# A change to a kernel

A Trainium2 kernel in raw Bass. Each change is traced through the code before it is run; then its result is given, and at the end why.

## The inputs

The reference program's inputs, by name, type and shape:

~~~text
x: float32 [8, 56, 128]
ctx_1024: float32 [8, 1500, 128]
L0_xattn_sa_ln_g: float32 [128]
L0_xattn_sa_ln_b: float32 [128]
L0_xattn_sa_in_w: float32 [384, 128]
L0_xattn_sa_in_b: float32 [384]
L0_xattn_sa_out_w: float32 [128, 128]
L0_xattn_sa_out_b: float32 [128]
L0_xattn_ca_q_ln_g: float32 [128]
L0_xattn_ca_q_ln_b: float32 [128]
L0_xattn_ca_kv_ln_g: float32 [128]
L0_xattn_ca_kv_ln_b: float32 [128]
L0_xattn_ca_in_w: float32 [384, 128]
L0_xattn_ca_in_b: float32 [384]
L0_xattn_ca_out_w: float32 [128, 128]
L0_xattn_ca_out_b: float32 [128]
L0_xattn_moe_ln_g: float32 [128]
L0_xattn_moe_ln_b: float32 [128]
L0_xattn_router_w: float32 [8, 128]
L0_xattn_router_b: float32 [8]
L0_xattn_e_fc1_w: float32 [8, 512, 128]
L0_xattn_e_fc1_b: float32 [8, 512]
L0_xattn_e_fc2_w: float32 [8, 128, 512]
L0_xattn_e_fc2_b: float32 [8, 128]
L1_xattn_Wq: float32 [128, 128]
L1_xattn_bq: float32 [128]
L1_xattn_Wk: float32 [128, 128]
L1_xattn_bk: float32 [128]
L1_xattn_Wv: float32 [128, 128]
L1_xattn_bv: float32 [128]
L1_xattn_Wo: float32 [128, 128]
L1_xattn_bo: float32 [128]
L1_xattn_ln_gamma: float32 [128]
L1_xattn_ln_beta: float32 [128]
~~~

## The kernel

This version passes the check below. Parts that the changes do not touch are left out, as marked.

~~~python
from contextlib import ExitStack
import numpy as np
import concourse.bass as bass
from concourse import mybir
ALU = mybir.AluOpType
ACT = mybir.ActivationFunctionType
AX = mybir.AxisListType
F32 = mybir.dt.float32
BF16 = mybir.dt.bfloat16
B, L, D, T = 8, 56, 128, 1500
H, DH = 16, 8
E, DFF = 8, 512
EPS = 1e-5
N = B * L
TT, TP = 4, 112
PAIRS = H // 2
# ... lines 17 to 19 left out
TERMS = len(K_PART)
# ... lines 21 to 23 left out
PC = 2 * L
KC = 125
NCH = T // KC
STEPS = NCH
HSTEP = STEPS // 2
TPAD = KC * (NCH - 1) + 128
THIRD = T // 3
CPT = NCH // 3
VW = 9
VCOLS = 160
SCALE = float(DH) ** -0.5
TILES = PAIRS * 3
CPE = DFF // D
FC1_AHEAD = 2
PTB = 4
WB = 3
N_LN = 5
RB0, TRI0 = 3 * D, 3 * D + E
K_STEP, BACK_STEP, V_STEP, FORTH_STEP, CTX_STEP = 0, 3, 4, 7, STEPS - 3
Q2_STEP, Q1_STEP = 1, 10
START_TILES = 18
def spread_tiles(own, per):
    tiles = [(0, j) for j in range(TILES - own, TILES)] + [(1, j) for j in range(TILES)]
    assert sum(per) == len(tiles)
    return [tiles[sum(per[:k]):sum(per[:k + 1])] for k in range(STEPS)]
STEP_TILES = spread_tiles(0, (3, 3, 3, 2, 2, 2, 2, 2, 1, 1, 2, 1))
OWN_MX_STEP, NEXT_MX_STEP = 1, 6
FIRST_TILES = spread_tiles(TILES - START_TILES, (3, 3, 3, 3, 2, 2, 3, 3, 2, 2, 2, 2))
FIRST_OWN_MX_STEP, FIRST_NEXT_MX_STEP = 3, 8
SA_STEPS = B + 4
SA_PIECES = {1: (("t", 0, 0), ("t", 0, 1)), 2: (("t", 0, 2),), 3: (("k", 0, 0),), 4: (("k", 0, 1),),
             5: (("k", 0, 2),), 7: (("t", 1, 0),), 8: (("t", 1, 1),), 9: (("t", 1, 2),)}
class Unit:
    def __init__(self, s, it, c):
        self.s, self.it, self.c = s, it, c
        self.par = c % 2
# ... lines 60 to 62 left out
    def exists(self):
        return self.it is not None or 0 <= self.c < B
    def first(self):
        return self.it is None and self.c == 0
    def tiles(self, k):
        if not (self + 1).exists():
# ... lines 69 to 72 left out
    def count(self, per, off):
        base = (B * self.s + self.c) * per + off
        return base if self.it is None else self.it * (2 * per) + base
# ... lines 76 to 78 left out
    def par_count(self, per, off):
        base = (B // 2 * self.s + self.c // 2) * per + off
        return base if self.it is None else self.it * per + base
def wait(eng, sem, value):
    if not isinstance(value, int) or value > 0:
        eng.wait_ge(sem, value)
def run_windows(s, window):
    for u in range(B):
        window(Unit(s, None, u))
def build_kernel(nc, x_in, ctx_in, ctxT_in, watt_in, vec_in, rows_in, rwT_in, w1T_in, w2T_in, b2_in,
                 ident_in, mask_in, out):
    with ExitStack() as ctx:
        def sb(name, shape, dt=F32):
            return ctx.enter_context(nc.sbuf_tensor(name, shape, dt))
        def sem(name):
            return ctx.enter_context(nc.semaphore(name))
        ST = ctx.enter_context(nc.psum_tensor("ST", [128, 2, 2, 512], F32))
        SM = ctx.enter_context(nc.psum_tensor("SM", [128, 2, 512], F32))
# ... lines 97 to 102 stand in the diff
        vec = sb("vec", [128, 3 * WB + 2 * N_LN + E * CPE])
        rows = sb("rows", [TP, 3 * D + E + E * E])
        watt = sb("watt", [128, 3, 4, 128])
        rwT = sb("rwT", [128, E])
        b2 = sb("b2", [E, 128])
        xt = sb("xt", [TP, TT, D])
        xn = sb("xn", [TP, TT, D])
        hT = sb("hT", [128, N])
        xstat = sb("xstat", [TP, TT, 6])
        xmv = sb("xmv", [TP, TT, 2])
# ... lines 113 to 115 left out
        euler = sb("euler", [TP, TT, E])
# ... lines 117 to 122 left out
        qst = [sb(f"qst{i}", [KROWS, PAIRS, PC], BF16) for i in range(2)]
# ... lines 124 to 134 left out
        PT = sb("PT", [128, PTB, 2, 4 * PC])
        po = sb("po", [128, 2 * PC])
        on = sb("on", [L, 2, H, DH])
        rden = sb("rden", [L, H])
        attnT = sb("attnT", [128, N])
        mxp = sb("mxp", [PC, PAIRS, 3])
        nmx = sb("nmx", [PC, 4])
        mparts = sb("mparts", [PC, MROWS, 4], BF16)
        mrow = sb("mrow", [MROWS * 4, 2, PC], BF16)
        mask = sb("mask", [128, H + 2])
        member = sb("member", [SROWS, 2])
        q_sa, k_sa = qf, qr
        qbd = sb("qbd", [128, 2, H, L])
        p_sa = sb("p_sa", [PC, 2, PAIRS, L])
        vaug_sa = sb("vaug_sa", [L, B, VCOLS])
        nmx_sa = sb("nmx_sa", [PC, PAIRS])
# ... lines 151 to 155 left out
        lg = sb("lg", [TP, TT, E])
        cmp = qbd[0:TP].rearrange("p s h q -> p (s h q)")[:, 0:2 * TT * E * E].rearrange(
            "p (s t e f) -> p s t e f", s=2, t=TT, e=E)
        rank = sb("rank", [TP, TT, E])
        top = sb("top", [TP, 3, TT])
        gates = sb("gates", [TP, TT, E])
        gT = sb("gT", [E, N])
        moe = sb("moe", [128, 4 * DFF + CPE * N])
        w1s = [moe[:, DFF * i:DFF * (i + 1)] for i in range(2)]
        w2s = [moe[:, DFF * (2 + i):DFF * (3 + i)].rearrange("f (c d) -> f c d", d=D) for i in range(2)]
        h1 = moe[:, 4 * DFF:].rearrange("f (c n) -> f c n", c=CPE)
        K_BANKS = (ST[:, 0, 0], ST[:, 0, 1], MI)
        def tile_bank(j, banks):
            if j % banks < banks - 2:
                return ST[0:PC, 1, j % banks, 0:THIRD]
            return SM[0:PC, j % 2, 0:THIRD]
# ... lines 172 to 175 left out
        def bias_v(layer):
            return vec[:, WB * layer + 2:WB * layer + 3]
        def ln_vec(n, which):
            at = 3 * WB + 2 * n + which
            return vec[:, at:at + 1]
        LN_SA, LN_CAQ, LN_CAKV, LN_MOE, LN_L1 = range(N_LN)
        X_LN = (LN_SA, LN_CAQ, LN_MOE, LN_L1)
        B1_AT = 3 * WB + 2 * N_LN
        ld_mask, ld_rows, ld_member = sem("ld_mask"), sem("ld_rows"), sem("ld_member")
# ... lines 185 to 191 stand in the diff
            sem("xstat_ready"), sem("xmv_ready"), sem("xvar_ready"), sem("xrstd_ready"), sem("xn_ready"))
        lnt_full, hT_ready, qp_full, qf_ready, q1_ready, qr_ready, q2_ready, q3_ready = (
            sem("lnt_full"), sem("hT_ready"), sem("qp_full"), sem("qf_ready"), sem("q1_ready"),
            sem("qr_ready"), sem("q2_ready"), sem("q3_ready"))
        qall_loaded = sem("qall_loaded")
        op_full, x_added = sem("op_full"), sem("x_added")
        sa_qp_full, sa_q, sa_kp_full, sa_k, sa_qbd, sa_vp_full, sa_v_evac, sa_sm_full, sa_max, sa_sub = (
            sem("sa_qp_full"), sem("sa_q"), sem("sa_kp_full"), sem("sa_k"), sem("sa_qbd"), sem("sa_vp_full"),
            sem("sa_v_evac"), sem("sa_sm_full"), sem("sa_max"), sem("sa_sub"))
        sa_exp, sa_tp_full, sa_pt, sa_pv, sa_po, sa_pot, sa_rden, sa_norm, sa_ont, sa_att = (
            sem("sa_exp"), sem("sa_tp_full"), sem("sa_pt"), sem("sa_pv"), sem("sa_po"), sem("sa_pot"),
            sem("sa_rden"), sem("sa_norm"), sem("sa_ont"), sem("sa_att"))
        wabs_ready, gam_full, gam_ready, thr_ready, tern1, tern2, tern3, wq_ready = (
            sem("wabs_ready"), sem("gam_full"), sem("gam_ready"), sem("thr_ready"), sem("tern1"), sem("tern2"),
            sem("tern3"), sem("wq_ready"))
        cstat_ready, cmv_ready, cvar_ready, crstd_ready, cn_ready = (
            sem("cstat_ready"), sem("cmv_ready"), sem("cvar_ready"), sem("crstd_ready"), sem("cn_ready"))
        xt_full, xt_evac, kp_full, k_evac, kr_done, k2_done, k3_done, vp_full, v_evac = (
            sem("xt_full"), sem("xt_evac"), sem("kp_full"), sem("k_evac"), sem("kr_done"), sem("k2_done"),
            sem("k3_done"), sem("vp_full"), sem("v_evac"))
        kst_loaded = [[sem(f"kst_loaded{h}{p}") for p in range(2)] for h in range(2)]
        qst_ready, sm_full, sm_red, nmx_ready, m1_ready, mparts_ready, mx_full, mx_evac = (
            sem("qst_ready"), sem("sm_full"), sem("sm_red"), sem("nmx_ready"), sem("m1_ready"),
            sem("mparts_ready"), sem("mx_full"), sem("mx_evac"))
        q_placed = [[sem(f"q_placed{h}{p}") for p in range(2)] for h in range(2)]
        shift_loaded = [[sem(f"shift_loaded{h}{p}") for p in range(2)] for h in range(2)]
        st_full, exp_done, pv_done, po_evac, pot_full, rden_ready, norm_done, ont_full, ont_evac = (
            sem("st_full"), sem("exp_done"), sem("pv_done"), sem("po_evac"), sem("pot_full"),
            sem("rden_ready"), sem("norm_done"), sem("ont_full"), sem("ont_evac"))
        rt_full, lg_ready, cmp_ready, rank_ready, gexp_in, gexp_done, gate_step, gates_ready = (
            sem("rt_full"), sem("lg_ready"), sem("cmp_ready"), sem("rank_ready"),
            sem("gexp_in"), sem("gexp_done"), sem("gate_step"), sem("gates_ready"))
        gt_full, gT_ready, b2_full, b2_added = sem("gt_full"), sem("gT_ready"), sem("b2_full"), sem("b2_added")
        fc1_full, gelu_done, fc2_step, expert_added = (
            sem("fc1_full"), sem("gelu_done"), sem("fc2_step"), sem("expert_added"))
        stored = sem("stored")
        block = ctx.enter_context(nc.Block())
        @block.sync
        def _(sp):
            sp.dma_start(xt[:], x_in.rearrange("(t p) d -> p t d", p=TP)).then_inc(ld_x, 16)
            sp.dma_start(ident[:], ident_in).then_inc(ld_x, 16)
            sp.dma_start(vec[:], vec_in).then_inc(ld_vec, 16)
            sp.dma_start(watt[:], watt_in.rearrange("l w i o -> i l w o")).then_inc(ld_w, 16)
            def load_ctx(n):
                if n.it is not None or n.c >= 2:
                    sp.wait_ge(xt_full, (n + -2).count(3, 3))
                src = ctx_in[bass.ds(n.u, 1)].rearrange("a (p c) d -> (a p) c d", c=NCH)
                sp.dma_start(cx[n.par][:], src).then_inc(ld_ctx[n.par], 16)
            def load_xT(n):
                sp.wait_ge(vp_full, (n + -2).count(3, 3))
                src = ctxT_in[bass.ds(n.u, 1)].rearrange("a d t -> (a d) t")
                sp.dma_start(xT[n.par][:], src).then_inc(ld_xT[n.par], 16)
            sp.dma_start(mask[:], mask_in).then_inc(ld_mask, 16)
            load_ctx(Unit(0, None, 0))
            load_ctx(Unit(0, None, 1))
            sp.dma_start(rows[:], rows_in.partition_broadcast(TP)).then_inc(ld_rows, 16)
            sp.dma_start(rwT[:], rwT_in).then_inc(ld_rows, 16)
            sp.dma_start(b2[:], b2_in).then_inc(ld_rows, 16)
# ... lines 250 to 258 stand in the diff
                    for t in range(TERMS):
                        if Q_PART[t] == part:
                            sp.dma_start(qall[t:SROWS:TERMS], qsplit[:, part, :]).then_inc(qall_loaded, 16)
            sp.wait_ge(padded, 1)
            for stack in kst:
                width = stack.shape[2]
                sp.dma_start(stack[SROWS:KROWS], ones_rows[:, 0:width].unsqueeze(1).broadcast_to(
                    [MROWS, PAIRS, width])).then_inc(ld_ones, 16)
            def restack(n, half):
                split = n.count(3, 3) if n.it is None else sp.to_reg(n.count(3, 3))
                if n.s or n.it is not None or n.c >= 2:
                    sp.wait_ge(st_full, (n + -2).count(STEPS, HSTEP * (half + 1)))
                sp.wait_ge(k3_done, split)
                for t in range(TERMS):
                    sp.dma_start(kst[n.par][t:SROWS:TERMS, 4 * half:4 * half + 4, 0:T],
                                 ksplit[n.par][64 * half:64 * half + 64, K_PART[t], :]
                                 ).then_inc(kst_loaded[half][n.par], 16)
            def place(n, half):
                if n.c == 1:
                    sp.wait_ge(qall_loaded, 16 * TERMS * (n.s + 1))
                if n.s or n.c >= 2:
                    sp.wait_ge(st_full, (n + -2).count(STEPS, HSTEP * (half + 1)))
                pairs = slice(4 * half, 4 * half + 4)
                for hh in range(2):
                    rows_of = slice(hh * DH * TERMS, (hh + 1) * DH * TERMS)
                    sp.dma_start(qst[n.par][rows_of, pairs, L * hh:L * (hh + 1)],
                                 qall[rows_of, pairs, L * n.c:L * (n.c + 1)]).then_inc(q_placed[half][n.par], 16)
            def shift(n, half):
                sp.wait_ge(mx_evac, n.count(2, half + 1))
                sp.dma_start(qst[n.par][SROWS:KROWS, 4 * half:4 * half + 4, :], mrow[:, half, :]
                             ).then_inc(shift_loaded[half][n.par], 16)
            def window(n):
                if n.s == 0 and (n + 4).exists():
                    load_ctx(n + 4)
                if (n + 1).exists():
                    place(n + 1, 1)
                    restack(n + 1, 1)
                shift(n, 1)
                if (n + 2).exists():
                    place(n + 2, 0)
                    restack(n + 2, 0)
                if (n + 1).exists():
                    shift(n + 1, 0)
# ... lines 302 to 308 stand in the diff
            restack(u0, 0)
            restack(u0, 1)
            load_qall(0)
            shift(u0, 0)
            place(u1, 0)
            restack(u1, 0)
            run_windows(0, window)
# ... lines 316 to 331 stand in the diff
            place(v0 + 1, 0)
            restack(v0 + 1, 0)
            run_windows(1, window)
            sp.wait_ge(x_added, 3)
            sp.dma_start(out.rearrange("(t p) d -> p t d", p=TP), xt[:]).then_inc(stored, 16)
            sp.wait_ge(stored, 16)
        @block.gpsimd
        def _(pool):
            nc.gpsimd.memset(half_neg[:], -0.5)
# ... lines 341 to 348 left out
            def spread_q(b):
                pool.wait_ge(sa_q, 1)
                wait(pool, sa_sm_full, b - 1)
                nc.gpsimd.tensor_tensor(
                    qbd[:, b % 2], q_sa[:, L * b:L * (b + 1)].unsqueeze(1).broadcast_to([128, H, L]),
                    mask[:, 0:H].unsqueeze(2).broadcast_to([128, H, L]), ALU.mult).then_inc(sa_qbd, 1)
# ... lines 355 to 380 left out
            def k_parts(n, ln_unit, between=None):
                k_rest(n, 0)
                k_rest(n, 1)
                if between is not None:
                    between()
                k_third_part(n, 0)
                k_rest(n, 2)
                k_third_part(n, 1)
                k_third_part(n, 2)
                if ln_unit is not None:
                    ctx_rstd(ln_unit)
            def window(n):
                if (n + 2).exists():
                    k_parts(n + 2, None)
                if n.s == 0 and (n + 3).exists():
                    ctx_normalise(n + 3)
                if n.s == 0 and (n + 4).exists():
# ... lines 398 to 400 left out
            u0, u1 = Unit(0, None, 0), Unit(0, None, 1)
# ... lines 402 to 404 left out
            for i in range(SA_STEPS):
                if i + 2 < B:
                    spread_q(i + 2)
                if i == 0:
                    ctx_rstd(u0)
                if i == 3:
                    ctx_rstd(u1)
                if i == 8:
                    ctx_rstd(u0 + 2)
                for kind, unit, third in SA_PIECES.get(i - 1, ()):
                    if kind == "k":
                        k_rest(u0, third)
                for kind, unit, third in SA_PIECES.get(i - 3, ()):
# ... lines 418 to 425 stand in the diff
            k_parts(v0, None, gates_exp)
            token_rstd(3)
            k_parts(v0 + 1, None)
            run_windows(1, window)
        @block.scalar
        def _(act):
            def evac_sa_v():
                for i in range(2):
                    act.wait_ge(sa_vp_full, i + 1)
                    if i == 0:
                        act.wait_ge(v_ones, 1)
                    dst = vaug_sa[:, 4 * i:4 * i + 4, 0:H * VW].rearrange("k b (h c) -> k b h c", c=VW)[:, :, :, 0:DH]
                    nc.scalar.activation(dst, ST[0:L, 0, i].rearrange("k (b h c) -> k b h c", b=4, c=DH),
                                         ACT.Copy).then_inc(sa_v_evac, 1)
            def evac_xT(n, thirds=range(3)):
                for i in thirds:
# ... lines 442 to 444 left out
                    nc.scalar.activation(xT[n.par][:, THIRD * i:THIRD * (i + 1)], MI[:, 0:THIRD], ACT.Identity,
                                         bias=ln_vec(LN_CAKV, 1), scale=ln_vec(LN_CAKV, 0)).then_inc(xt_evac, 1)
            def evac_k(n, i, bank=MI):
# ... lines 448 to 453 left out
                nc.scalar.activation(kf[:, c], bank[:, 0:THIRD], ACT.Identity, bias=bias_k(n.s + 1)).then_inc(k_evac, 1)
                nc.scalar.activation(ksplit[n.par][:, 0, c], bank[:, 0:THIRD], ACT.Identity,
                                     bias=bias_k(n.s + 1)).then_inc(k_evac, 1)
            def evac_v(n, i):
                act.wait_ge(vp_full, n.count(3, i + 1))
                if i == 0:
                    if n.s == 0 and n.it is None and n.c < 2:
                        act.wait_ge(v_ones, 1)
                    else:
                        act.wait_ge(pv_done, (n + -2).count(STEPS, STEPS))
                dst = vaug[n.par][:, CPT * i:CPT * (i + 1), 0:H * VW].rearrange(
                    "k b (h c) -> k b h c", c=VW)[:, :, :, 0:DH]
                nc.scalar.activation(dst, MI[0:KC, :].rearrange("k (b h c) -> k b h c", b=CPT, c=DH),
# ... lines 467 to 474 left out
            def exp_step(n, k):
                act.wait_ge(st_full, n.count(STEPS, k + 1))
                wait(act, pv_done, n.count(STEPS, k + 1 - PTB))
                nc.scalar.activation(PT[:, k % PTB], ST[:, k % 2, :, 0:4 * PC], ACT.Exp, scale=SCALE
                                     ).then_inc(exp_done, 1)
            def evac_po(n):
                act.wait_ge(pv_done, n.count(STEPS, STEPS))
                nc.scalar.activation(po[:], PO[:, 0:2 * PC], ACT.Copy).then_inc(po_evac, 1)
            def evac_on(n):
                act.wait_ge(ld_vec, 16)
                act.wait_ge(ont_full, n.count(1, 1))
                nc.scalar.activation(attnT[:, bass.ds(n.u * L, L)], OT, ACT.Identity,
                                     bias=bias_v(n.s + 1)).then_inc(ont_evac, 1)
            def window(n):
                own_mx, next_mx = n.mx_steps()
                for k in range(STEPS):
                    if k == own_mx:
                        evac_mx(n, 1)
                    if k == next_mx and (n + 1).exists():
                        evac_mx(n + 1, 0)
                    if k == FORTH_STEP and (n + -1).exists():
                        evac_on(n + -1)
                    exp_step(n, k)
                    if k == 0 and (n + -1).exists():
                        evac_po(n + -1)
                    if 0 <= k - K_STEP < 3 and (n + 2).exists():
                        evac_k(n + 2, k - K_STEP)
                    if 0 <= k - V_STEP < 3 and (n + 1).exists():
                        evac_v(n + 1, k - V_STEP)
                    if 0 <= k - CTX_STEP < 3 and n.s == 0 and (n + 3).exists():
                        evac_xT(n + 3, (k - CTX_STEP,))
# ... lines 506 to 514 left out
            def finish_pass(s):
                last = Unit(s, None, B - 1)
# ... lines 517 to 519 left out
            nc.scalar.activation(identb[:], ident[:], ACT.Copy).then_inc(identb_ready, 1)
            act.wait_ge(ld_vec, 16)
            act.wait_ge(sa_kp_full, 1)
            nc.scalar.activation(k_sa[:], PO[:, 0:N], ACT.Identity, bias=bias_k(0)).then_inc(sa_k, 1)
            evac_sa_v()
            u0, u1 = Unit(0, None, 0), Unit(0, None, 1)
# ... lines 526 to 531 left out
            for i in range(SA_STEPS):
# ... lines 533 to 535 left out
                if 0 <= i - 4 < B:
                    b = i - 4
                    act.wait_ge(sa_ont, b + 1)
                    nc.scalar.activation(attnT[:, L * b:L * (b + 1)], ST[:, (i - 1) % 2, 1, 4 * PC:4 * PC + L],
                                         ACT.Identity, bias=bias_v(0)).then_inc(sa_att, 1)
                if 0 <= i - 1 < B:
# ... lines 542 to 544 left out
                    nc.scalar.activation(PT[0:L, b % 2], ST[0:L, b % 2, :, 0:4 * PC], ACT.Copy).then_inc(sa_pt, 1)
                if i < B:
                    act.wait_ge(sa_sub, i + 1)
                    nc.scalar.activation(p_sa[:, i % 2], p_sa[:, i % 2], ACT.Exp, scale=SCALE).then_inc(sa_exp, 1)
                if 0 <= i - 2 < B:
# ... lines 550 to 552 left out
                    nc.scalar.activation(po[:], PO[:, 0:2 * PC], ACT.Copy).then_inc(sa_po, 1)
                if len(pieces) > 1:
                    evac_piece(*pieces[1])
            for i in range(3):
                evac_k(u1, i, K_BANKS[i])
            start_pass(0)
            run_windows(0, window)
            finish_pass(0)
            v0 = Unit(1, None, 0)
            for i in range(3):
                evac_k(v0, i, K_BANKS[i])
            def gelus(it):
# ... lines 565 to 577 stand in the diff
            start_pass(1)
            run_windows(1, window)
            finish_pass(1)
        @block.vector
        def _(dve):
            def token_ln(n):
                if n == 0:
                    dve.wait_ge(ld_x, 32)
                elif n == 3:
                    dve.wait_ge(expert_added, E)
# ... lines 588 to 658 left out
                nc.vector.tensor_tensor(mparts[:, 1], nmx[:], mparts[:, 0], ALU.subtract).then_inc(mparts_ready, 1)
            def place_q(n, half):
                if n.it is None and n.c == 0 and half == 0:
                    dve.wait_ge(qall_loaded, 16 * TERMS * (n.s + 1))
                    dve.wait_ge(ld_member, 32)
                if n.s:
                    dve.wait_ge(st_full, (n + -2).count(STEPS, HSTEP * (half + 1)))
                pairs = slice(4 * half, 4 * half + 4)
                for hh in range(2):
                    last = nc.vector.tensor_scalar(
# ... lines 669 to 683 stand in the diff
                                        ).then_inc(x_added, 1)
            def ternary_weights():
                dve.wait_ge(gam_ready, 1)
                nc.vector.tensor_scalar(thr[:, 0], gam[:], EPS, 0.5, ALU.add, ALU.mult)
                nc.vector.tensor_scalar(thr[:, 1], gam[:], EPS, -0.5, ALU.add, ALU.mult).then_inc(thr_ready, 1)
                dve.wait_ge(thr_ready, 1)
                for w in range(4):
                    nc.vector.tensor_scalar(wt[:, 0, w], watt[:, 2, w], thr[:, 0, w:w + 1], None, ALU.is_gt)
                    last = nc.vector.tensor_scalar(wt[:, 1, w], watt[:, 2, w], thr[:, 1, w:w + 1], None, ALU.is_lt)
# ... lines 693 to 701 left out
                nc.vector.tensor_tensor(watt[:, 2], watt[:, 2], wt[:, 1], ALU.add).then_inc(wq_ready, 1)
            def window(n):
                nxt, k_unit = n + 1, n + 2
                ln_unit = n + 4 if n.s == 0 and (n + 4).exists() else None
                if not nxt.exists():
                    max_parts(n, 1)
                for k in range(STEPS):
                    tiles = n.tiles(k)
                    if tiles:
                        reduce_tile(n + tiles[0][0], tiles[0][1])
                        if k == 0 and not n.first():
                            max_parts(n, 1)
                    if k == BACK_STEP and (n + -1).exists():
                        normalise_unit(n + -1)
                    if nxt.exists():
                        for ahead, j in tiles[1:]:
                            reduce_tile(n + ahead, j)
                            if not ahead and j == TILES - 1:
                                max_parts(n, 1)
                        if (1, TILES // 2 - 1) in tiles:
# ... lines 722 to 728 stand in the diff
                            ctx_stats(ln_unit, range(3 * (k - 4), 3 * (k - 3)))
                        if k == 9:
                            dve.wait_ge(cstat_ready, ln_unit.count(1, 1))
                            ctx_aggregate(ln_unit)
            every = range(NCH)
            u0, u1 = Unit(0, None, 0), Unit(0, None, 1)
            for buf in (vaug_sa, vaug[0], vaug[1]):
                last = nc.vector.memset(buf[:], 1.0)
            last.then_inc(v_ones, 1)
# ... lines 738 to 743 left out
            nc.vector.tensor_scalar(q_sa[:], MI[:, 0:N], bias_q(0), None, ALU.add).then_inc(sa_q, 1)
# ... lines 745 to 748 left out
            for i in range(SA_STEPS):
                if i < B:
                    dve.wait_ge(sa_sm_full, i + 1)
                    wait(dve, sa_sub, i)
                    scores = SM[0:PC, 0, 0:N].rearrange("q (p k) -> q p k", p=PAIRS)
# ... lines 754 to 756 left out
                    nc.vector.tensor_tensor(p_sa[:, i % 2], scores,
                                            nmx_sa[:].unsqueeze(2).broadcast_to([PC, PAIRS, L]), ALU.add
                                            ).then_inc(sa_sub, 1)
                if 0 <= i - 3 < B:
                    normalise(SM[:, 1], sa_pot, sa_rden, sa_norm, i - 2, i - 2, (i - 3) % 2)
# ... lines 762 to 764 left out
                if i == 0:
                    dve.wait_ge(gam_full, 1)
                    nc.vector.tensor_copy(gam[:], MI[:, 0:4]).then_inc(gam_ready, 1)
                    ctx_normalise(u0, (0, 1))
                if i == 1:
                    ctx_normalise(u0, (2,))
                    ctx_stats(u1, every)
                if i == 2:
                    dve.wait_ge(cstat_ready, u1.count(1, 1))
                    ctx_aggregate(u1)
                if i == 4:
                    ctx_normalise(u1, (0,))
                if i == 5:
                    ctx_normalise(u1, (1, 2))
# ... lines 779 to 804 left out
            def finish_pass(s):
                normalise_unit(Unit(s, None, B - 1))
# ... lines 807 to 816 left out
            rb = rows[:, RB0:RB0 + E].unsqueeze(1).broadcast_to([TP, TT, E])
            nc.vector.tensor_tensor(lg[:], SM[0:TP, 1, 0:TT * E].rearrange("p (t e) -> p t e", t=TT), rb, ALU.add
                                    ).then_inc(lg_ready, 1)
            dve.wait_ge(lg_ready, 1)
            mine = lg[:].unsqueeze(3).broadcast_to([TP, TT, E, E])
            other = lg[:].unsqueeze(2).broadcast_to([TP, TT, E, E])
            tri = rows[:, TRI0:TRI0 + E * E].unsqueeze(1).broadcast_to([TP, TT, E * E])
# ... lines 824 to 834 left out
            nc.vector.tensor_tensor(lg[:], lg[:], top[:, 0].unsqueeze(2).broadcast_to([TP, TT, E]), ALU.subtract
# ... lines 836 to 846 left out
            nc.vector.tensor_tensor(gates[:], gates[:], top[:, 2].unsqueeze(2).broadcast_to([TP, TT, E]), ALU.mult
# ... lines 848 to 850 left out
            def add_experts(it):
                for j in range(2):
                    dve.wait_ge(fc2_step, it * (2 * CPE) + (j + 1) * CPE)
                    wait(dve, expert_added, it * 2 + j)
                    for t in range(TT):
                        last = nc.vector.scalar_tensor_tensor(
                            out=xt[:, t], in0=SM[0:TP, j, D * t:D * (t + 1)], scalar=gates[:, t, bass.ds(it * 2 + j, 1)],
                            in1=xt[:, t], op0=ALU.mult, op1=ALU.add)
                    last.then_inc(expert_added, 1)
            dve.wait_ge(gates_ready, 1)
            dve.wait_ge(gt_full, 1)
            nc.vector.tensor_copy(gT[:], MI[0:E, 0:N]).then_inc(gT_ready, 1)
            add_experts(0)
            dve.wait_ge(b2_full, 1)
            dve.wait_ge(expert_added, 2)
# ... lines 866 to 872 stand in the diff
            split_q(1)
            start_pass(1)
            run_windows(1, window)
            finish_pass(1)
        @block.tensor
        def _(pe):
            mm = nc.tensor.matmul
            def misc_free(prev):
                if prev is not None:
                    pe.wait_ge(*prev)
            def transpose_tokens(n):
                pe.wait_ge(xn_ready, n + 1)
                for t in range(TT):
                    last = nc.tensor.transpose(SM[:, 0, TP * t:TP * (t + 1)], xn[:, t], ident[0:TP, 0:TP])
                last.then_inc(lnt_full, 1)
            def project_q(n, ln):
                pe.wait_ge(hT_ready, ln + 1)
                mm(SM[:, 0, 0:N], watt[:, n + 1, 0], hT[:], start=True, stop=True).then_inc(qp_full, 1)
            def project_out(n, done):
                pe.wait_ge(*done)
                for t in range(TT):
                    tile = PO[0:TP, D * t:D * (t + 1)]
                    mm(tile, attnT[:, TP * t:TP * (t + 1)], watt[:, n, 3], start=True, stop=False)
                    last = mm(tile, ones_row[:], rows[0:1, D * n:D * (n + 1)], start=False, stop=True)
                last.then_inc(op_full, 1)
            def transpose_ctx(n, i, prev):
                misc_free(prev)
                pe.wait_ge(cn_ready, n.count(3, i + 1))
                for c in range(CPT):
                    last = nc.tensor.transpose(MI[:, KC * c:KC * (c + 1)], cx[n.par][:, CPT * i + c],
                                               ident[0:KC, 0:KC])
                last.then_inc(xt_full, 1)
                return xt_evac, n.count(3, i + 1)
            def project_k(n, i, prev, bank=MI):
                misc_free(prev)
# ... lines 908 to 911 left out
                mm(bank[:, 0:THIRD], watt[:, n.s + 1, 1], xT[n.par][:, THIRD * i:THIRD * (i + 1)],
                   start=True, stop=True).then_inc(kp_full, 1)
                return k_evac, n.count(6, 2 * i + 2)
            def project_v(n, i, prev):
                misc_free(prev)
                if i == 0 and n.s == 0:
                    pe.wait_ge(xt_evac, n.count(3, 3))
                for c in range(CPT):
                    at = KC * (CPT * i + c)
                    last = mm(MI[0:KC, D * c:D * (c + 1)], xT[n.par][:, at:at + KC], watt[:, n.s + 1, 2],
                              start=True, stop=True)
                last.then_inc(vp_full, 1)
                return v_evac, n.count(3, i + 1)
            def project_k_apart(n, prev):
                for i in range(3):
                    last = project_k(n, i, prev, K_BANKS[i])
                return last
            def transpose_max(n, half):
                if n.first() and n.s == 0 and half == 0:
                    pe.wait_ge(identb_ready, 1)
# ... lines 932 to 949 stand in the diff
                   ).then_inc(ont_full, 1)
            def scores(n, k):
                half = k // HSTEP
                if k % HSTEP == 0:
                    pe.wait_ge(shift_loaded[half][n.par], n.par_count(16, 16))
                wait(pe, exp_done, n.count(STEPS, k - 1))
                for cc in range(2):
                    at = KC * (2 * (k % HSTEP) + cc)
                    for p in range(4):
                        last = mm(ST[:, k % 2, cc, PC * p:PC * (p + 1)], kst[n.par][:, 4 * half + p, at:at + 128],
# ... lines 960 to 964 left out
                if k == next_mx and (n + 1).exists():
                    transpose_max(n + 1, 0)
                if k == FORTH_STEP and (n + -1).exists():
# ... lines 968 to 973 left out
            def max_tile(n, j, banks=2):
# ... lines 975 to 981 left out
                at = THIRD * (j % 3)
                mm(tile_bank(j, banks), qst[n.par][0:SROWS, j // 3], kst[n.par][0:SROWS, j // 3, at:at + THIRD],
                   start=True, stop=True).then_inc(sm_full, 1)
            def values(n, k):
                half = k // HSTEP
                pe.wait_ge(exp_done, n.count(STEPS, k + 1))
                if k == 0:
                    wait(pe, po_evac, n.count(1, 0))
                if k < HSTEP:
                    pe.wait_ge(v_evac, n.count(3, (2 * k + 1) // CPT + 1))
                for cc in range(2):
                    c = 2 * (k % HSTEP) + cc
                    for p in range(4):
                        at = 2 * VW * (4 * half + p)
                        last = mm(PO[32 * p:32 * p + 32, PC * half:PC * (half + 1)], vaug[n.par][:, c, at:at + 32],
                                  PT[0:KC, k % PTB, cc, PC * p:PC * (p + 1)], start=(k == 0 and cc == 0),
                                  stop=(k % HSTEP == HSTEP - 1 and cc == 1), skip_group_check=True)
                last.then_inc(pv_done, 1)
            def window(n):
                nxt, k_unit, prv = n + 1, n + 2, n + -1
                ln_unit = n + 3 if n.s == 0 and (n + 3).exists() else None
                if n.s == 0 and k_unit.exists():
# ... lines 1004 to 1006 left out
                for k in range(STEPS):
# ... lines 1008 to 1011 left out
                    if k % 2 == 0 and (k or prv.exists()):
                        of = n if k else prv
                        values(of, (k - 2) % STEPS)
                        values(of, (k - 1) % STEPS)
                    for tile in tiles[1:-1]:
                        max_tile(*tile)
                    if 0 <= k - K_STEP < 3 and k_unit.exists():
                        prev = project_k(k_unit, k - K_STEP, prev)
                    if k == BACK_STEP and prv.exists():
                        prev = output_back(prv, prev)
                    if 0 <= k - V_STEP < 3 and nxt.exists():
                        prev = project_v(nxt, k - V_STEP, prev)
                    if 0 <= k - CTX_STEP < 3 and ln_unit is not None:
                        prev = transpose_ctx(ln_unit, k - CTX_STEP, prev)
# ... lines 1026 to 1028 left out
            u0, u1 = Unit(0, None, 0), Unit(0, None, 1)
# ... lines 1030 to 1033 left out
            mm(MI[:, 0:N], watt[:, 0, 0], hT[:], start=True, stop=True).then_inc(sa_qp_full, 1)
            mm(PO[:, 0:N], watt[:, 0, 1], hT[:], start=True, stop=True).then_inc(sa_kp_full, 1)
            for i in range(2):
                for c in range(4):
                    b = 4 * i + c
                    last = mm(ST[0:L, 0, i, D * c:D * (c + 1)], hT[:, L * b:L * (b + 1)], watt[:, 0, 2],
# ... lines 1040 to 1044 left out
            mm(MI[:, 0:4], mean_w[:], wabs[:], start=True, stop=True).then_inc(gam_full, 1)
# ... lines 1046 to 1051 left out
            for i in range(SA_STEPS):
                pieces = SA_PIECES.get(i, ())
                if i < B:
# ... lines 1055 to 1058 left out
                    for p in range(PAIRS):
                        last = mm(SM[0:PC, 0, L * p:L * (p + 1)],
                                  qbd[:, i % 2, 2 * p:2 * p + 2].rearrange("n h q -> n (h q)"),
                                  k_sa[:, L * i:L * (i + 1)], start=True, stop=True)
# ... lines 1063 to 1065 left out
                if 0 <= i - 1 < B:
# ... lines 1067 to 1071 left out
                    for p in range(PAIRS):
                        last = nc.tensor.transpose(ST[0:L, b % 2, p // 4, PC * (p % 4):PC * (p % 4 + 1)],
                                                   p_sa[:, b % 2, p], ident[0:PC, 0:PC])
                    last.then_inc(sa_tp_full, 1)
                if 0 <= i - 4 < B:
                    b = i - 4
                    pe.wait_ge(sa_norm, b + 1)
                    if i - 1 >= B:
                        pe.wait_ge(sa_pt, min(i - 2, B))
                        pe.wait_ge(sa_att, b - 1)
                    nc.tensor.transpose(ST[:, (i - 1) % 2, 1, 4 * PC:4 * PC + L],
                                        on[:, b % 2].rearrange("q h d -> q (h d)"), ident[0:L, 0:L]
                                        ).then_inc(sa_ont, 1)
                if 0 <= i - 2 < B:
# ... lines 1086 to 1090 left out
                    for p in range(PAIRS):
                        half, q = p // 4, p % 4
                        last = mm(PO[32 * q:32 * q + 32, PC * half:PC * (half + 1)],
                                  vaug_sa[:, b, 2 * VW * p:2 * VW * p + 32],
                                  PT[0:L, b % 2, half, PC * q:PC * (q + 1)], start=(half == 0), stop=True,
                                  skip_group_check=True)
# ... lines 1097 to 1099 left out
                if 0 <= i - 3 < B:
# ... lines 1101 to 1105 left out
            project_out(0, (sa_att, B))
            prev = project_k_apart(u1, prev)
# ... lines 1108 to 1121 left out
            def finish_pass(s):
                last = Unit(s, None, B - 1)
                k_unit = Unit(1, None, 0) if s == 0 else None
                values(last, STEPS - 2)
                values(last, STEPS - 1)
# ... lines 1127 to 1139 left out
            project_out(1, (ont_evac, B))
            v0 = Unit(1, None, 0)
            transpose_tokens(2)
            pe.wait_ge(hT_ready, 3)
            for t in range(TT):
                last = mm(SM[0:TP, 1, E * t:E * (t + 1)], hT[:, TP * t:TP * (t + 1)], rwT[:], start=True, stop=True)
            last.then_inc(rt_full, 1)
            def transpose_gates():
                pe.wait_ge(gates_ready, 1)
                for t in range(TT):
                    last = nc.tensor.transpose(MI[0:E, TP * t:TP * (t + 1)], gates[:, t], ident[0:TP, 0:TP])
                last.then_inc(gt_full, 1)
            def experts(it):
# ... lines 1153 to 1169 stand in the diff
                                  start=(c == 0 and t == 0), stop=(c == CPE - 1), skip_group_check=True)
                    last.then_inc(fc2_step, 1)
                for i in range(FC1_AHEAD):
                    fc1(i)
                for i in range(2 * CPE):
# ... lines 1175 to 1181 stand in the diff
            pe.wait_ge(gT_ready, 1)
# ... lines 1183 to 1189 stand in the diff
            transpose_tokens(3)
            project_q(1, 3)
            start_pass(1, prev)
            run_windows(1, window)
            prev = finish_pass(1)
            project_out(2, (ont_evac, 2 * B))
def _orders():
    n = np.arange(D)
    q_order = (n % PAIRS) * PR + n // PAIRS
    k_order = ((n // 64) * 4 + n % 4) * PR + n % 64 // 4
    half, member, pair, dim = n // 64, n // 32 % 2, n // 8 % 4, n % 8
    o_order = (8 * half + 2 * pair + member) * DH + dim
    return q_order, k_order, o_order
def kernel(**inputs):
# ... lines 1204 to 1221 left out
    columns += list(a["L0_xattn_e_fc1_b"].reshape(E * CPE, D))
    before = np.tril(np.ones((E, E), np.float32), -1)
    arrays = {
# ... lines 1225 to 1233 left out
        "w2T": a["L0_xattn_e_fc2_w"].transpose(0, 2, 1).reshape(E, CPE, D, D).transpose(0, 2, 1, 3),
        "b2": a["L0_xattn_e_fc2_b"],
        "ident": np.eye(D, dtype=np.float32),
        "mask": np.concatenate([q_order[:, None] // DH == np.arange(H),
# ... lines 1238 to 1247 left out
    return result.results[0]["out_x"].reshape(B, L, D)
~~~

## The check

Each version is built for the chip and then run in the instruction-level simulator with its race detector on. The run must end, and the outputs must be finite and agree with the reference within bounds. A version can fail by a data race, a semaphore race, a deadlock, NaN or inf, wrong values, a read of memory that it has not written, or a refusal by the build. The simulator fills memory that was never written with NaN and refuses most reads of bytes that still belong to an earlier tile.

## Change 1, to the kernel above

~~~diff
--- before.py
+++ after.py
@@ -97,6 +97,7 @@
         PO = ctx.enter_context(nc.psum_tensor("PO", [128, 512], F32))
         MI = ctx.enter_context(nc.psum_tensor("MI", [128, 512], F32))
         MX = [ST[0:MROWS * 4, k % 2, 0, 4 * PC:4 * PC + L].bitcast(BF16) for k in (NEXT_MX_STEP, OWN_MX_STEP)]
+        BACK = PO[:, 256:256 + H * VW]
         OT = ST[:, FORTH_STEP % 2, 1, 4 * PC:4 * PC + L]
         ident = sb("ident", [128, 128])
         identb = sb("identb", [128, 128], BF16)
@@ -185,7 +186,8 @@
         ld_x, ld_vec, ld_w, ld_ones = sem("ld_x"), sem("ld_vec"), sem("ld_w"), sem("ld_ones")
         ld_ctx = [sem(f"ld_ctx{i}") for i in range(2)]
         ld_xT = [sem(f"ld_xT{i}") for i in range(2)]
-        ld_exp = [sem(f"ld_exp{i}") for i in range(2)]
+        ld_w1 = [sem(f"ld_w1{i}") for i in range(2)]
+        ld_w2 = [sem(f"ld_w2{i}") for i in range(2)]
         padded, v_ones = sem("padded"), sem("v_ones")
         identb_ready = sem("identb_ready")
         xstat_ready, xmv_ready, xvar_ready, xrstd_ready, xn_ready = (
@@ -250,9 +252,15 @@
             for hh in range(2):
                 sp.dma_start(member[hh * DH * TERMS:(hh + 1) * DH * TERMS],
                              mask_in[hh * DH, H:H + 2].partition_broadcast(DH * TERMS)).then_inc(ld_member, 16)
-            def load_expert(e, j):
-                sp.dma_start(w1s[j], w1T_in[bass.ds(e, 1)].rearrange("a i f -> (a i) f")).then_inc(ld_exp[j], 16)
-                sp.dma_start(w2s[j], w2T_in[bass.ds(e, 1)].rearrange("a f c d -> (a f) c d")).then_inc(ld_exp[j], 16)
+            def load_w1(e):
+                if e >= 2:
+                    sp.wait_ge(fc1_full, (e - 1) * CPE)
+                sp.dma_start(w1s[e % 2], w1T_in[bass.ds(e, 1)].rearrange("a i f -> (a i) f")).then_inc(ld_w1[e % 2], 16)
+            def load_w2(e):
+                if e >= 2:
+                    sp.wait_ge(fc2_step, (e - 1) * CPE)
+                sp.dma_start(w2s[e % 2], w2T_in[bass.ds(e, 1)].rearrange("a f c d -> (a f) c d")).then_inc(
+                    ld_w2[e % 2], 16)
             def load_qall(n):
                 for part, ready in enumerate((q1_ready, q2_ready, q3_ready)):
                     sp.wait_ge(ready, n + 1)
@@ -302,7 +310,8 @@
                 if n.s == 1 and (n + 3).exists():
                     load_xT(n + 3)
                 if n.s == 0 and n.c in (3, 4):
-                    load_expert(n.c - 3, n.c - 3)
+                    load_w1(n.c - 3)
+                    load_w2(n.c - 3)
             u0, u1 = Unit(0, None, 0), Unit(0, None, 1)
             load_ctx(Unit(0, None, 2))
             load_ctx(Unit(0, None, 3))
@@ -316,16 +325,15 @@
             v0 = Unit(1, None, 0)
             load_xT(v0)
             load_xT(v0 + 1)
-            sp.wait_ge(fc2_step, CPE)
-            load_expert(2, 0)
-            sp.wait_ge(fc2_step, 2 * CPE)
-            load_expert(3, 1)
+            load_w1(2)
+            load_w2(2)
+            load_w1(3)
             restack(v0, 0)
             restack(v0, 1)
-            with sp.Fori(1, 3) as it:
-                for j in range(2):
-                    sp.wait_ge(fc2_step, it * (2 * CPE) + (j + 1) * CPE)
-                    load_expert(it * 2 + (j + 2), j)
+            load_w2(3)
+            for e in range(4, E):
+                load_w1(e)
+                load_w2(e)
             load_qall(1)
             load_xT(v0 + 2)
             shift(v0, 0)
@@ -418,8 +426,8 @@
                     if kind == "k":
                         k_third_part(u0, third)
             token_rstd(1)
+            k_parts(u1, None)
             ctx_rstd(u0 + 3)
-            k_parts(u1, None)
             run_windows(0, window)
             token_rstd(2)
             v0 = Unit(1, None, 0)
@@ -565,13 +573,13 @@
                 for i in range(2 * CPE):
                     act.wait_ge(ld_vec, 16)
                     act.wait_ge(fc1_full, it * (2 * CPE) + (i + 1))
-                    if not isinstance(it, int) or i >= CPE:
+                    if it or i >= CPE:
                         act.wait_ge(fc2_step, it * (2 * CPE) + (i + 1 - CPE))
                     c = i % CPE
                     nc.scalar.activation(h1[:, c], ST[:, c // 2, c % 2, 0:N], ACT.Gelu,
                                          bias=vec[:, bass.ds(it * (2 * CPE) + (B1_AT + i), 1)]).then_inc(gelu_done, 1)
             gelus(0)
-            with act.Fori(1, E // 2) as it:
+            for it in range(1, E // 2):
                 gelus(it)
             for i in range(3):
                 evac_k(v0 + 1, i, K_BANKS[i])
@@ -669,15 +677,15 @@
                         qst[n.par][0:SROWS, pairs, L * hh:L * (hh + 1)], qall[:, pairs, bass.ds(n.u * L, L)],
                         member[:, hh:hh + 1], None, ALU.mult)
                 last.then_inc(qst_ready, 1)
-            def normalise(bank, full, rden_sem, done, full_at, rden_at, par):
+            def normalise(back, full, rden_sem, done, full_at, rden_at, par):
                 dve.wait_ge(full, full_at)
-                heads = bank[0:L].rearrange("q (h x) -> q h x", x=32)
+                heads = back[0:L, 0:H * VW].rearrange("q (h x) -> q h x", x=VW)
                 nc.vector.reciprocal(rden[:], heads[:, :, DH]).then_inc(rden_sem, 1)
                 dve.wait_ge(rden_sem, rden_at)
                 nc.vector.tensor_tensor(on[:, par], heads[:, :, 0:DH],
                                         rden[:].unsqueeze(2).broadcast_to([L, H, DH]), ALU.mult).then_inc(done, 1)
             def normalise_unit(n):
-                normalise(MI, pot_full, rden_ready, norm_done, n.count(1, 1), n.count(1, 1), n.par)
+                normalise(BACK, pot_full, rden_ready, norm_done, n.count(1, 1), n.count(1, 1), n.par)
             def add_projection(n):
                 dve.wait_ge(op_full, n + 1)
                 nc.vector.tensor_tensor(xt[:], xt[:], PO[0:TP, :].rearrange("p (t d) -> p t d", t=TT), ALU.add
@@ -722,7 +730,7 @@
                             max_parts(nxt, 0)
                     if 0 <= k - K_STEP - 1 < 3 and k_unit.exists():
                         k_second_part(k_unit, k - K_STEP - 1)
-                    if n.s == 0 and n.c == B - 3 and k == HSTEP:
+                    if n.s == 0 and n.c == B - 1 and k == 0:
                         ternary_weights()
                     if ln_unit is not None:
                         if k in (4, 5, 6, 7):
@@ -866,7 +874,7 @@
             nc.vector.tensor_tensor(xt[:], xt[:], MI[0:TP, :].rearrange("p (t d) -> p t d", t=TT), ALU.add
                                     ).then_inc(b2_added, 1)
             dve.wait_ge(b2_added, 1)
-            with dve.Fori(1, E // 2) as it:
+            for it in range(1, E // 2):
                 add_experts(it)
             token_ln(3)
             token_gain(3)
@@ -932,18 +940,19 @@
                 pe.wait_ge(mparts_ready, n.count(2, half + 1))
                 nc.tensor.transpose(MX[half], mparts[:].rearrange("q m p -> q (m p)"),
                                     identb[0:PC, 0:PC]).then_inc(mx_full, 1)
-            def transpose_po(bank):
+            def transpose_po(back):
+                rows_of = ident[:].rearrange("k (p x) -> k p x", x=32)
                 for half in range(2):
                     for hh in range(2):
-                        at = 256 * half + (128 - VW) * hh
-                        last = mm(bank[0:L, at:at + 128], po[:, PC * half + L * hh:PC * half + L * (hh + 1)],
-                                  ident[:], start=True, stop=True, skip_group_check=True)
+                        at = 4 * VW * (2 * half + hh)
+                        last = mm(back[0:L, at:at + 4 * VW], po[:, PC * half + L * hh:PC * half + L * (hh + 1)],
+                                  rows_of[:, :, VW * hh:VW * (hh + 1)], start=True, stop=True,
+                                  skip_group_check=True)
                 return last
             def output_back(n, prev):
-                misc_free(prev)
                 pe.wait_ge(po_evac, n.count(1, 1))
-                transpose_po(MI).then_inc(pot_full, 1)
-                return norm_done, n.count(1, 1)
+                transpose_po(BACK).then_inc(pot_full, 1)
+                return prev
             def output_forth(n):
                 pe.wait_ge(norm_done, n.count(1, 1))
                 mm(OT, on[:, n.par].rearrange("q h d -> q (h d)"), ident[0:L, 0:L], start=True, stop=True
@@ -1153,17 +1162,19 @@
                 def fc1(i):
                     j, c = i // CPE, i % CPE
                     if c == 0:
-                        pe.wait_ge(ld_exp[j], it * 32 + 32)
-                    if not isinstance(it, int) or i >= CPE:
+                        pe.wait_ge(ld_w1[j], it * 16 + 16)
+                    if it or i >= CPE:
                         pe.wait_ge(gelu_done, it * (2 * CPE) + (i + 1 - CPE))
                     mm(ST[:, c // 2, c % 2, 0:N], w1s[j][:, D * c:D * (c + 1)], hT[:], start=True, stop=True
                        ).then_inc(fc1_full, 1)
                 def fc2(i):
                     j, c = i // CPE, i % CPE
                     pe.wait_ge(gelu_done, it * (2 * CPE) + (i + 1))
-                    if i == 0 and isinstance(it, int):
+                    if c == 0:
+                        pe.wait_ge(ld_w2[j], it * 16 + 16)
+                    if i == 0 and it == 0:
                         pe.wait_ge(lg_ready, 1)
-                    if c == 0 and not isinstance(it, int):
+                    if c == 0 and it:
                         pe.wait_ge(expert_added, it * 2 + (j - 1))
                     for t in range(TT):
                         last = mm(SM[0:TP, j, D * t:D * (t + 1)], h1[:, c, TP * t:TP * (t + 1)], w2s[j][:, c],
@@ -1175,7 +1186,7 @@
                     if i + FC1_AHEAD < 2 * CPE:
                         fc1(i + FC1_AHEAD)
                     fc2(i)
-                    if isinstance(it, int) and i == CPE - 1:
+                    if it == 0 and i == CPE - 1:
                         transpose_gates()
             misc_free(prev)
             experts(0)
@@ -1183,7 +1194,7 @@
             for t in range(TT):
                 last = mm(MI[0:TP, D * t:D * (t + 1)], gT[:, TP * t:TP * (t + 1)], b2[:], start=True, stop=True)
             last.then_inc(b2_full, 1)
-            with pe.Fori(1, E // 2) as it:
+            for it in range(1, E // 2):
                 experts(it)
             prev = (b2_added, 1)
             prev = project_k_apart(v0 + 1, prev)
~~~

### Trace

1. Hunks in order.
   - `BACK = PO[:, 256:256 + H * VW]`: a new view, columns 256..399 of the `PO` bank.
   - `ld_exp` is split into `ld_w1`/`ld_w2`. `load_expert` becomes `load_w1`/`load_w2`, with waits on `fc1_full`/`fc2_step`. The SP loop is unrolled and reordered around `restack(v0, ...)`.
   - Pool: `k_parts(u1, None)` now precedes `ctx_rstd(u0 + 3)`.
   - ACT, DVE and PE expert loops are unrolled, with `isinstance` tests replaced by tests on `it`.
   - `normalise` reads heads at stride `VW` = 9. `normalise_unit` reads `BACK` instead of `MI`.
   - `ternary_weights()` moves from unit 5, step 6 to unit 7, step 0.
   - `transpose_po` writes 36 columns per piece. `output_back` writes `BACK`, drops `misc_free(prev)` and returns `prev`.
   - `fc1`/`fc2` wait on separate load semaphores.

2. Expert weights: can a load overwrite weights in use? `load_w1(2)` waits `fc1_full >= 4`, when expert 0's four fc1 matmuls are done, and writes `w1s[0]`. `load_w1(7)` waits 24, the end of expert 5, and writes `w1s[1]`. `load_w2(e)` waits `fc2_step >= (e - 1) * 4`, the end of expert e-2's fc2. Both are safe. A PE wait of `it * 16 + 16` on `ld_w1[j]` is 16, 32, 48, 64, one DMA per trip. Each slot's next DMA follows consumption of the previous one, so two DMAs never fill one count, the case the Trainium skill's DMA page warns about.

3. Does the SP order close a cycle? `load_w1(3)` waits `fc1_full >= 8` and `load_w2(3)` waits `fc2_step >= 8`, both met by `experts(0)` on weights loaded in the first pass or just before. `restack(v0, ...)` sits between them and waits `k3_done` from Pool, as in the old order before later experts. The Pool lines before `k_parts(v0, None, gates_exp)` are partly left out. The printed lines show no cycle.

4. Unrolled counts: at `it` = 1, `i` = 0, ACT waits `fc2_step >= 8 + 1 - 4` = 5 and PE fc1 waits `gelu_done >= 5`. At `it` = 0 the tests still skip `i < 4`. With `it` = 1, `j` = 0, fc2 waits `expert_added >= 1`, which frees `SM[:, 0]`. At `it` = 3, `j` = 1 it waits 6, which frees `SM[:, 1]` after expert 5. These match the former loops.

5. Is the new transpose layout right? `rows_of[:, :, VW * hh:VW * (hh + 1)]` selects `po` rows 32p + 9hh + x, 36 columns, placed at 36 * (2 * half + hh). Head h therefore starts at 9h, in order half, member, pair. The old layout put member 1 at 256 * half + 119, whose row 32p + 9 lands at 256 * half + 128 + 32p, so head order is unchanged. The last column is 108 + 36 = 144, and 256 + 144 = 400 fits in 512. The moving operand is fp32 SBUF with 36 elements, and output goes to PSUM partitions 0..55. Layout closes.

6. Moved blocks: `ternary_weights()` at unit 7, step 0 still precedes DVE's `finish_pass(0)`, and its readers wait on `wq_ready` in lines left out. The Pool swap makes the `u1` key parts come first. `ctx_rstd(u0 + 3)` still precedes Pool's window 0, where `ctx_normalise(n + 3)` needs it. Its DVE partner is left out, so no finding rests on it.

7. Does dropping `misc_free(prev)` leave `MI` unprotected? `output_back` no longer touches `MI`. It returns the `prev` it was given, so at k = 4 `project_v` waits for the last `project_k` evacuation. `MI` closes.

8. Is `PO` free when `output_back` writes it? Take window n = unit 1, s = 0.
   - k = 0: `values(prv, 10)`, `values(prv, 11)`; ACT then runs `evac_po(prv)`.
   - k = 2: `values(n, 0)`, `values(n, 1)`. The first waits `po_evac`, then its cc = 0 matmuls use `start=(k == 0 and cc == 0)`.
   - k = 3: `output_back(prv, prev)` waits `po_evac` (already met) and issues four matmuls into `PO[0:56, 256:400]`, each `start=True`.
   - k = 4: `values(n, 2)`, `values(n, 3)`, all with start false, into `PO[32p:32p+32, 0:112]`.
   
   The data columns are disjoint: 0..223 against 256..399. The question is the written bits.

9. Per the Trainium skill's PSUM page, a `first_mm` matmul clears bits over the whole 2 KiB bank on every 32-partition quadrant it writes. Output on 56 partitions covers quadrants 0 and 1. So at k = 3 the bits of columns 0..111 there, set by `values(n, 0)` and `values(n, 1)`, are cleared. The cc = 0 matmul of `values(n, 2)` has start false, finds clear bits, and overwrites. Pairs 0 and 1 of half 0 lose both steps, chunks c = 0..3 of 12. Quadrants 2 and 3 keep their sums.
   `skip_group_check=True` is set on both sides, so the group check is skipped.

10. Could another order save it? All these matmuls sit on PE in program order, and the TensorE page states that matmuls start and complete in order. The loss is therefore the same on every schedule, for seven units per pass (each with a predecessor). Half 1 starts with `values(n, 6)`, after the clear, and is intact. Numerator and ones column lose the same 500 keys, so `rden` is finite and the ratio is a softmax over 1000 of 1500 keys for four heads. That is finite and wrong, and it flows into `attnT`, `project_out(1, ...)`, the router and the output.

11. Second question on the same bank: DVE's `normalise_unit(n + -1)` at k = 3 reads `BACK` after `pot_full`, while PE goes on to `values(n, 2)`. That waits `exp_done`, which ACT raises without `norm_done`. The printed lines before it hold no PE wait on `norm_done`, which `output_forth` takes only at k = 7. Formerly the `MI` chain carried it. The bytes are disjoint but bank and quadrants are shared, so a collision is possible when DVE lags. Between them PE must still run the remaining work of steps 3 and 4, while normalise is two short DVE instructions. An overlap depends on timing or on how strictly the detector treats banks.

12. Weighing: the cleared accumulation of steps 8 to 10 is certain on every schedule and raises no error of its own. The bank conflict of step 11 is possible and would be reported earlier if it fires. Expert loading, layout and counts hold. The forecast is finite outputs off the reference, with a PSUM bank conflict as the main alternative.

Verdict before the run: it gives wrong values (chance of passing: 4 in 100).

### Result

The version failed with a data race.

~~~text
PsumBankConflict: PSUM bank conflict (core 0): PE WRITE(PO) and the earlier DVE READ(PO) both use PSUM bank 6, partitions 0-31, and nothing orders them: the earlier instruction is DVE instruction #319 and engine PE is only synchronized with DVE instructions through #318.
Prior Instruction I-2745 : DVE Reciprocal wait:S[pot_full]>=1 out=[dt.float32@rden_set:[[16, 56], [1, 16]]] in=[dt.float32@PO_set+264:[[512, 56], [9, 16]]]  update:S[rden_ready]++1
Current Instruction I-4897 :  PE Matmult wait:S[v_evac]>=5 out=[dt.float32@PO_set:[[512, 32], [1, 112]]] in=[dt.float32@PT_set+1792:[[3584, 125], [1, 112]], dt.float32@vaug1_set+640:[[1920, 125], [1, 32]]] start_tensor_calc=False stop_tensor_calc=False tile_size=(128, 32) tile_position=(0, 0) 
~~~

## Trying a fix

Step 11 found it: DVE #319 is `normalise`'s reciprocal on `BACK`; the Matmult on `vaug1_set+640` is `values(n, 2)` of unit 1. PE must wait `norm_done` there. Steps 8 to 10 also hold: `output_back` may start accumulation only after its pass's last unit.

~~~diff
--- before.py
+++ after.py
@@ -941,5 +941,5 @@
                 nc.tensor.transpose(MX[half], mparts[:].rearrange("q m p -> q (m p)"),
                                     identb[0:PC, 0:PC]).then_inc(mx_full, 1)
-            def transpose_po(back):
+            def transpose_po(back, start=True):
                 rows_of = ident[:].rearrange("k (p x) -> k p x", x=32)
                 for half in range(2):
@@ -947,10 +947,10 @@
                         at = 4 * VW * (2 * half + hh)
                         last = mm(back[0:L, at:at + 4 * VW], po[:, PC * half + L * hh:PC * half + L * (hh + 1)],
-                                  rows_of[:, :, VW * hh:VW * (hh + 1)], start=True, stop=True,
+                                  rows_of[:, :, VW * hh:VW * (hh + 1)], start=start, stop=True,
                                   skip_group_check=True)
                 return last
             def output_back(n, prev):
                 pe.wait_ge(po_evac, n.count(1, 1))
-                transpose_po(BACK).then_inc(pot_full, 1)
+                transpose_po(BACK, start=not (n + 1).exists()).then_inc(pot_full, 1)
                 return prev
             def output_forth(n):
@@ -999,4 +999,6 @@
                 if k < HSTEP:
                     pe.wait_ge(v_evac, n.count(3, (2 * k + 1) // CPT + 1))
+                if k == 2 and (n + -1).exists():
+                    pe.wait_ge(norm_done, (n + -1).count(1, 1))
                 for cc in range(2):
                     c = 2 * (k % HSTEP) + cc
~~~

`norm_done` follows both DVE reads, so the next `PO` write is ordered, and DVE's step 3 needs nothing from PE's step 4. `values(n, 0)` clears the whole bank's bits in each quadrant, so the back matmuls overwrite with start false and keep the sums. The last unit, with no later clear, starts afresh. The left-out `finish_pass` lines, which likely call `output_back`, and later faults hidden by this one are the main risks. Chance of passing: 82 in 100.

The patched version passed the check.

The run confirms that the patched version has no unordered pair and gives right values in the check; it was not run on a chip. It was not shown which hunk each result needs, since the wait and the `start` flag ran together. The patch cures both faults and keeps `BACK` in `PO` and `MI` free of it. It gives up PE running `values(n, 2)` beside the normalise. That DVE needs nothing from PE's step 4, and the `finish_pass` call, were guesses at left-out lines.

## Why change 1 failed

PSUM is guarded by bank and 32-partition quadrant, not by address: the message applies this, and the Trainium skill's PSUM page states it. Before the change, `misc_free(prev)` and `return norm_done, n.count(1, 1)` made the next writer of `MI` wait for the normalise, and no accumulation shared that bank. On a chip an actual overlap raises `PSUM_COLLISION` and mostly corrupts the read; it depends on timing. The certain harm is the lost partial sums.

The trace in hindsight. Step 12 went wrong, resting on step 11's close: "An overlap depends on timing or on how strictly the detector treats banks". Step 11 had the missing wait but left open whether the detector needs an overlap in time, and step 12 weighed the conflict as if it did. The message names only a shared bank and quadrant with nothing that orders the two, and the check compares values only once the run ends. A missing order in unit 1 therefore outranks sums compared at the end. Step 12 even said that the conflict "would be reported earlier if it fires".

The printed loops pointed the same way. DVE reduces `tiles[0]`, then calls `normalise_unit`, then reduces `tiles[1:]`. With `banks=2` and two tiles at step 3, PE's score-tile waits likely reach only the reduction before it, which fits #318.

Steps 8 to 10 hold by the PSUM page, but no run tested them alone. The patched version removes both faults at once, so its pass does not show that the lost sums would have failed the comparison.

To carry over. When a result moves into free columns of a PSUM bank that another accumulation uses, check both the bits its `start=True` clears and whether every later PE write to that bank and quadrant is ordered after the other engine's reads, by its own wait or by an earlier one. An unordered pair of two engines in one bank and quadrant is reported ahead of wrong values, even where the two would not overlap in time.
